# A change to a kernel

A Trainium2 kernel in Tile for eight cores. Each change is traced through the code before it is run; then its result is given, and at the end why.

## The inputs

From the reference program:

~~~python
kernel_name = 'mk_adaln_d2_jaxref_r8_0ebbdf'
~~~

The reference program's inputs, by name, type and shape, before any split over the cores:

~~~text
L0_attn_x: bfloat16 [8, 512, 128]
L0_attn_w_qkv: bfloat16 [384, 128]
L0_attn_w_out: bfloat16 [128, 128]
L0_attn_b_out: bfloat16 [128]
L0_ffn_gate_w: bfloat16 [8, 128]
L0_ffn_w1: bfloat16 [8, 128, 352]
L0_ffn_w2: bfloat16 [8, 352, 128]
L0_ffn_w3: bfloat16 [8, 128, 352]
L0_ffn_sw1: bfloat16 [128, 192]
L0_ffn_sw2: bfloat16 [192, 128]
L0_ffn_sw3: bfloat16 [128, 192]
L0_c: bfloat16 [8, 128]
L0_wmod: bfloat16 [128, 768]
L1_attn_wq_lat: bfloat16 [128, 32]
L1_attn_wk_lat: bfloat16 [128, 32]
L1_attn_wv_lat: bfloat16 [128, 32]
L1_attn_wq_heads: bfloat16 [32, 128]
L1_attn_wk_heads: bfloat16 [32, 128]
L1_attn_wv_heads: bfloat16 [32, 128]
L1_attn_w_proj: bfloat16 [128, 128]
L1_attn_b_proj: bfloat16 [128]
L1_ffn_Wr: bfloat16 [128, 8]
L1_ffn_W1: bfloat16 [8, 128, 128]
L1_ffn_W2: bfloat16 [8, 128, 128]
L1_c: bfloat16 [8, 128]
L1_wmod: bfloat16 [128, 768]
~~~

## The kernel

This version passes the check below. Parts that the changes do not touch are left out, as marked.

~~~python
import concourse.bass as bass
import concourse.tile as tile
from concourse import mybir
BF = mybir.dt.bfloat16
F32 = mybir.dt.float32
FR = mybir.dt.float32r
U32 = mybir.dt.uint32
I32 = mybir.dt.int32
AF = mybir.ActivationFunctionType
ALU = mybir.AluOpType
AX = mybir.AxisListType
ENG = mybir.EngineType
# ... lines 13 to 19 left out
        "L1_c": (ax, None),
    }
# ... lines 22 to 28 stand in the diff
        tc.psum_pool(name="ps", bufs=2) as pp,
        nc.allow_low_precision("bf16 matmul operands"),
        nc.allow_non_contiguous_dma("small parameter loads"),
    ):
        made = {}
        def W(name, shape, dt=BF):
            if name not in made:
                made[name] = wp.tile(shape, dt, name=name)
            return made[name]
        def T(name, shape, dt=BF, bufs=2):
# ... lines 39 to 46 stand in the diff
        wmod = [W(f"wmod{i}", [128, 768]) for i in range(2)]
        xin = ins["L0_attn_x"][0].rearrange("(t p) d -> p t d", p=128)
        S.preload_act_table_set("natural_log_exp_and_others")
        nc.sync.dma_start(out=x0[:, 0:2], in_=xin[:, 0:2])
# ... lines 51 to 65 left out
        sw2 = W("sw2", [128, 2, 128])
# ... lines 67 to 69 left out
        w2b = W("w2b", [96, 8, 128])
        fw1 = W("fw1", [128, 8, 128])
        fw2 = W("fw2", [128, 8, 128])
# ... lines 73 to 90 left out
        wr = W("wr", [128, 8])
# ... lines 92 to 99 left out
        G.affine_select(out=ident[:], in_=onesq[:], pattern=[[1, 128]], base=0,
                        channel_multiplier=-1, compare_op=ALU.is_equal, fill=0.0)
# ... lines 102 to 125 left out
        half = W("half", [128, 16], F32)
# ... lines 127 to 130 left out
        G.affine_select(out=cmask[:], in_=onesq[:], pattern=[[1, 128]], base=0,
                        channel_multiplier=-1, compare_op=ALU.is_ge, fill=0.0)
        G.memset(wpad[1][:], 0.0)
        G.memset(va[1][:, :, :, 8:9], 1.0)
        G.memset(sw1[:, 192:256], 0.0)
# ... lines 136 to 141 stand in the diff
        def silu_c(L):
            ng = W(f"ng{L}", [128, 1], F32)
            V.tensor_scalar(ng[:], cc[:, L:L + 1], -1.0, 80.0, op0=ALU.mult, op1=ALU.min)
# ... lines 145 to 151 left out
            mps = scratch()
            for i in range(6):
                P.matmul(mps[:, i:i + 1], wmod[L][:, i * 128:(i + 1) * 128], sc[:, L:L + 1], start=True, stop=True)
            yield
# ... lines 156 to 163 stand in the diff
            rs = T("rs", [128, 2], F32)[:, 0:nt]
            for t in range(nt):
                V.bn_stats(st[:, t, :], xt[:, t, :])
# ... lines 167 to 169 left out
            if on_act:
                S.activation(rs, mv[:, 0:nt, 1], AF.Ln, bias=epsb[:])
                S.activation(rs, rs, AF.Exp, scale=-0.5)
            else:
# ... lines 174 to 180 stand in the diff
                V.tensor_scalar(xh[:, t, :], xt[:, t, :], mv[:, t, 0:1], rs[:, t:t + 1],
                                op0=ALU.subtract, op1=ALU.mult)
            yield
# ... lines 184 to 191 stand in the diff
            if s == 0:
                cp(wpad[L][:, 0, :, 0:16].rearrange("p h (c d) -> p h c d", c=2),
                   w.unsqueeze(2).to_broadcast([128, 16, 2, 8]))
            else:
                cp(wpad[L][:, 1, :, 0:8], w)
        def values(L, hT, t0, on_act=False):
            vps = scratch()
            for t in range(2):
                P.matmul(vps[:, t * 128:(t + 1) * 128], hT[:, t * 128:(t + 1) * 128], wvT[L][:], start=True, stop=True)
# ... lines 201 to 206 stand in the diff
        def qk_tokens(L, hT, t0, qk, g0, ng, shift, k_act=False):
            lo = t0 * 128
            pk, pq = scratch()[:, 0:256 * ng], scratch()[:, 0:256 * ng]
            for s, p in ((1, pk), (0, pq)):
                for i in range(ng):
                    P.matmul(p[:, i * 256:i * 256 + 256], wgrp(L, s, g0 + i), hT, start=True, stop=True)
            yield
            dq, dk = (qk[s][:, g0:g0 + ng, lo:lo + 256] for s in range(2))
            r = lambda a: a.rearrange("p (a b) -> p a b", a=ng)
# ... lines 216 to 225 stand in the diff
            if k_act:
# ... lines 227 to 236 stand in the diff
                V.memset(z[:], 0.0)
                nk = 4 if L == 0 else t + 1
                for h in range(16):
                    g, j = divmod(h, 4)
                    r = slice(32 * j, 32 * j + 8)
                    s = scratch()
                    P.matmul(s[:, 0:nk * 128], qk[0][r, g, t * 128:t * 128 + 128], qk[1][r, g, 0:nk * 128],
                             start=True, stop=True)
# ... lines 245 to 255 stand in the diff
            n = nt * 128
            ls = lst[:, 4 * L + t0:4 * L + t0 + nt, :]
            V.tensor_scalar(ls, o[:, :, :, 8], 1e-37, None, op0=ALU.max)
            rc = T("rc", [128, 2, 16], F32)
            V.reciprocal(rc[:, 0:nt], ls)
            yield
# ... lines 262 to 267 stand in the diff
                P.transpose(tp[:, t * 128:(t + 1) * 128], on[:, t, :], ident[:])
# ... lines 269 to 274 stand in the diff
            for t in range(nt):
                P.matmul(y[:, t * 128:(t + 1) * 128], oT[:, t * 128:(t + 1) * 128], wo,
# ... lines 277 to 282 stand in the diff
            for t in range(nt):
                P.matmul(lg[:, t * 8:(t + 1) * 8], hT[:, t * 128:(t + 1) * 128], gT, start=True, stop=True)
            if inside:
                inside()
# ... lines 287 to 292 stand in the diff
            ss = T("ss", [128, 2], F32)[:, 0:nt]
            for t in range(nt):
                V.max(v8[:, t, :], ls[:, t, :])
            V.tensor_tensor(ex, ls, v8[:, :, 0:1].to_broadcast([128, nt, 8]), op=ALU.subtract)
# ... lines 297 to 323 left out
        def scaled(hT, cb, nt, xs, *experts):
            n = nt * 128
            ne = 512 // n
            for e in experts or range(0, 8, ne):
                p = scratch()
                for k in range(ne):
                    for t in range(nt):
                        P.matmul(p[:, k * n + t * 128:k * n + t * 128 + 128],
                                 cb[:, t, e + k:e + k + 1].to_broadcast([128, 128]), ident[:], start=True, stop=True)
# ... lines 333 to 341 stand in the diff
            n = nt * 128
            ne = 512 // n
            y = open_acc(n)
            for e in range(0, 8, ne):
                s = scratch()
                for k in range(ne):
                    P.matmul(s[:, k * n:(k + 1) * n], fw1[:, e + k, :], xs[:, e + k, :], start=True, stop=True)
                yield
# ... lines 350 to 355 stand in the diff
                for k in range(ne):
                    for t in range(nt):
                        P.matmul(y[:, t * 128:t * 128 + 128], q[:, k * n + t * 128:k * n + t * 128 + 128],
# ... lines 359 to 364 stand in the diff
            q = W(f"ql{i}", [128, 1024])
            r = W(f"rl{i}", [128, 1024])
            hid = []
            def hidden():
                for b in range(2):
                    hid.append(scratch())
                    for k in range(4):
                        P.matmul(hid[b][:, k * 128:(k + 1) * 128], fw1[:, 4 * b + k, :], hT, start=True, stop=True)
            def relu(b):
                sl = slice(512 * b, 512 * b + 512)
                if on_act:
# ... lines 376 to 381 stand in the diff
            rt = route(hT, 1, wr[:], "exp", cf[:], hidden)
            for k, _ in enumerate(rt):
# ... lines 384 to 387 left out
            ac = W(f"ac{i}", [128, 2, 128], F32)
            for b in range(2):
# ... lines 390 to 394 left out
                for k in range(4):
                    a = ac[:, k % 2, :]
                    yk, ck = y[:, k * 128:(k + 1) * 128], cf[:, 0, 4 * b + k:4 * b + k + 1]
                    if b == 0 and k == 1:
                        V.tensor_scalar(a, yk, ck, None, op0=ALU.mult)
                    else:
# ... lines 401 to 406 stand in the diff
        class Job:
# ... lines 408 to 415 stand in the diff
            def pe1(self):
                g, j0 = divmod(self.pr, 2)
                q0 = self.q0
                self.s = s = big()
                for kk in range(2):
                    kt = 2 * self.u + kk
                    for a in range(2):
                        r = slice(64 * j0 + 32 * a, 64 * j0 + 32 * a + 32)
                        P.matmul(s[:, a * 512 + kk * 256:a * 512 + kk * 256 + 256],
                                 qk0[1][r, g, kt * 128:(kt + 1) * 128], qk0[0][r, g, q0 * 128:q0 * 128 + 256],
                                 start=True, stop=True)
# ... lines 427 to 432 stand in the diff
                    for t in range(2):
                        for kk in range(2):
                            c0 = a * 512 + kk * 256 + t * 128
                            h = 2 * self.pr + a
                            P.matmul(o[:, t, h, :], self.p[:, c0:c0 + 128], va[0][:, 2 * self.u + kk, h, :],
                                     start=False, stop=self.u == 1 and kk == 1, skip_group_check=True)
        def open_o(box, nt):
            box.append(open_acc(144 * nt).rearrange("p (t h d) -> p t h d", t=nt, d=9))
        class Attn1(Job):
            def __init__(self, q0, nt, pr, box, safe):
                self.q0, self.nt, self.pr, self.box, self.safe = q0, nt, pr, box, safe
                self.blocks, c = [], 0
                for kt in range(q0 + nt):
                    f = max(kt, q0)
                    self.blocks.append((kt, c, f))
                    c += (q0 + nt - f) * 128
                self.c = c
            def pe1(self):
                g, j0 = divmod(self.pr, 2)
                self.s = s = big()
                for kt, c0, f in self.blocks:
                    w = (self.q0 + self.nt - f) * 128
                    for a in range(2):
                        r = slice(64 * j0 + 32 * a, 64 * j0 + 32 * a + 32)
                        P.matmul(s[:, a * 512 + c0:a * 512 + c0 + w], qk1[1][r, g, kt * 128:(kt + 1) * 128],
                                 qk1[0][r, g, f * 128:f * 128 + w], start=True, stop=True)
# ... lines 459 to 462 left out
            def act(self):
                if self.safe:
                    for a in range(2):
                        dv = self.diag(self.s)[:, a]
                        V.tensor_tensor(dv, dv, nmask[:].unsqueeze(1).to_broadcast([128, self.nt, 128]), op=ALU.add)
# ... lines 468 to 473 stand in the diff
                    eng = G if self.q0 == 3 and self.pr < 7 else V
                    eng.tensor_tensor(dv, dv, cmask[:].unsqueeze(1).unsqueeze(1).to_broadcast([128, 2, self.nt, 128]),
                                      op=ALU.mult)
            def pe2(self):
                o, nt, q0 = self.box[0], self.nt, self.q0
                for a in range(2):
                    for t in range(nt):
                        bl = [b for b in self.blocks if b[2] <= q0 + t]
                        for i, (kt, c0, f) in enumerate(bl):
                            cc0 = a * 512 + c0 + (q0 + t - f) * 128
                            P.matmul(o[:, t, 2 * self.pr + a, :], self.p[:, cc0:cc0 + 128], va[1][:, kt, 2 * self.pr + a, :],
                                     start=False, stop=i == len(bl) - 1, skip_group_check=True)
        class Ffn0(Job):
            def __init__(self, rows, chunks, split, box, i):
                self.rows, self.chunks, self.split, self.box, self.i, self.last = rows, chunks, split, box, i, i == 12
            def pe1(self):
                r = self.rows
                if self.i % 3 == 2:
                    self.s1, self.s3 = scratch(), scratch()
                else:
                    s = big()
                    self.s1, self.s3 = s[:, 0:512], s[:, 512:1024]
                for i, (a, _, _, h, _) in enumerate(self.chunks):
# ... lines 497 to 502 stand in the diff
                S.activation(self.sl[0:r], self.s1[0:r], AF.Silu)
# ... lines 504 to 509 stand in the diff
                if self.split:
# ... lines 511 to 516 stand in the diff
                    for t in range(2):
                        P.matmul(y[:, t * 128:t * 128 + 128], self.g[0:r, i * 256 + t * 128:i * 256 + t * 128 + 128], c[4],
                                 start=False, stop=self.last and i == 1, skip_group_check=True)
        def ffn0_jobs(hT, xs, box, splits):
            todo = [(128, [(sw1[:, c * 128:c * 128 + 128], sw3[:, c * 128:c * 128 + 128], hT, hT, sw2[:, c, :])
                           for c in range(2)])]
            for e in range(0, 8, 2):
                for k in range(2):
                    todo.append((128, [(w1[:, e + k, c * 128:(c + 1) * 128], w3[:, e + k, c * 128:(c + 1) * 128],
                                        xs[:, e + k, :], hT, w2a[:, 8 * c + e + k, :]) for c in range(2)]))
                todo.append((96, [(w1[:, e + k, 256:352], w3[:, e + k, 256:352], xs[:, e + k, :], hT, w2b[:, e + k, :])
                                  for k in range(2)]))
# ... lines 529 to 594 stand in the diff
        gB = W("gB", [128, 4, 128], F32)
        def prep0():
            tps = scratch(BF)
            for i in (1, 0, 2):
                P.transpose(tps[:, i * 128:(i + 1) * 128], wqkv[:, i, :], ident[:])
            yield
# ... lines 601 to 606 stand in the diff
            for L in range(2):
                for i, k in enumerate((2, 5)):
                    P.matmul(gps[:, (2 * L + i) * 128:(2 * L + i + 1) * 128],
# ... lines 610 to 613 left out
            gbf = gB[:].rearrange("p a b -> p (a b)")
# ... lines 615 to 643 stand in the diff
            P.transpose(tp3[0:96, 128:256], wlat[:].rearrange("p a b -> p (a b)"), ident[:])
            yield
# ... lines 646 to 651 stand in the diff
                r = slice(32 * i, 32 * i + 32)
                P.matmul(p[:, 0:128], latT[r, :], whd[r, :], start=True, stop=True)
                yield
                if i < 2:
# ... lines 656 to 661 stand in the diff
        xc = W("xc", [128, 4, 128], F32)
        yo1 = W("yo1", [128, 384])
        yo2 = W("yo2", [128, 130])
        qk0 = [W(f"qk0{s}", [128, 4, 512], FR) for s in range(2)]
# ... lines 666 to 668 left out
        xs0 = [W(f"xs0{i}", [128, 8, 256]) for i in range(2)]
        xs1 = [W("xs10", [128, 8, 256])]
        def layers(safe, early_send=None):
            sh0, sh1 = ("max", "max") if safe else ("self", "none")
            hT = [W(f"hTa{i}", [128, 256], FR) for i in range(2)]
            h1 = [W(f"h1{i}", [128, 256]) for i in range(2)]
# ... lines 675 to 765 stand in the diff
                yield from project(1, o[0], t0, nt, wos[1][:], bo[1], xb[:, t0:t0 + nt, :], xc[:, t0:t0 + nt, :])
                yield from layer_norm(xc[:, t0:t0 + nt, :], nt, modc[:, 1, 4:5], modc[:, 1, 3:4], h4[i][:], on_act)
                if i:
# ... lines 769 to 802 stand in the diff
        def check(sl, col):
# ... lines 804 to 815 left out
        def gather(ev, yo):
            with tc.collective(replica_groups=groups, shared_outs=[ev[:]], sems=1) as col:
                (recv,) = col.sems
                inc = col.remote_dma_broadcast_einops(ev[:], yo[:], remote_sem=recv, repeat="R p f -> S p R f")
# ... lines 820 to 838 left out
        with tc.tile_critical(name="flag", done={(rd, 5): [flag]}):
            val = nc.values_load(flag[0:1, 0:1], min_val=0, max_val=1)
            for eng in (nc.sync, S, P, V, G):
                eng.sem_inc(rd, 1)
# ... lines 843 to 855 left out
~~~

## The check

Each version is built for the chip and then run in the instruction-level simulator with its race detector on. The run must end, and the outputs must be finite and agree with the reference within bounds. A version can fail by a data race, a semaphore race, a deadlock, NaN or inf, wrong values, a read of memory that it has not written, or a refusal by the build. The simulator fills memory that was never written with NaN and refuses most reads of bytes that still belong to an earlier tile. Tile gives a tile its slot at its first write; tiles of one tag take their slots in the order in which the code first writes them, while other ready work may be reordered; a deadlock over slots is found when the kernel is built.

## Change 1, to the kernel above

~~~diff
--- before.py
+++ after.py
@@ -22,7 +22,44 @@
 def kernel(tc: tile.TileContext, ins: dict, outs: list) -> None:
     nc = tc.nc
     out = outs[0]
-    V, S, P, G = nc.vector, nc.scalar, nc.tensor, nc.gpsimd
+    clock = {"V": 0.0, "S": 0.0, "P": 0.0, "G": 0.0}
+    state = {"rec": None, "pe": 1.2, "act": None}
+    def cost(e, name, args, kw):
+        o = kw.get("out", args[0])
+        n = 1
+        for d in o.shape[1:]:
+            n *= d
+        if e == "P":
+            src = kw.get("rhs", args[2]) if name == "matmul" else args[1]
+            c = n / state["pe"] * (4 if src.dtype == F32 else 1)
+            return c / 2 if name == "matmul" and src.shape[0] == 32 else max(c, 27)
+        if e == "S":
+            f = args[2] if name == "activation" else AF.Copy
+            load = 0
+            if f in (AF.Silu, AF.Exp, AF.Ln) and (f == AF.Silu) != state["act"]:
+                state["act"], load = f == AF.Silu, 1283
+            return load + 55 + 0.833 * n
+        ins_ = [a for a in list(args[1:]) + list(kw.values()) if hasattr(a, "dtype") and hasattr(a, "shape")]
+        if e == "G":
+            if kw.get("op") == ALU.pow:
+                return 320 + 165 * n
+            return 60 + n * (2.1 if name == "tensor_tensor" else 1.1)
+        psum = any("PSUM" in str(a.space) for a in ins_)
+        if psum or name in ("bn_stats", "scalar_tensor_tensor", "select") or any(a.dtype in (F32, FR) and len(ins_) > 1 for a in ins_):
+            return 65 + 1.04 * n + (60 if n < 64 else 0)
+        return 125 if n < 64 else 70 + 0.53 * n
+    class Eng:
+        def __init__(self, key, eng):
+            self.key, self.eng = key, eng
+        def __getattr__(self, name):
+            f = getattr(self.eng, name)
+            def call(*args, **kw):
+                if state["rec"] is not None:
+                    state["rec"].append((self.key, name, f, args, kw))
+                    return None
+                return f(*args, **kw)
+            return call
+    V, S, P, G = Eng("V", nc.vector), Eng("S", nc.scalar), Eng("P", nc.tensor), Eng("G", nc.gpsimd)
     with (
         tc.sbuf_pool(name="w", bufs=1) as wp,
         tc.sbuf_pool(name="a", bufs=2) as ap_,
@@ -39,8 +76,17 @@
             return ap_.tile(shape, dt, name=name, tag=name, bufs=bufs)
         def PS(name="m", shape=(128, 512), dt=F32):
             return pp.tile(list(shape), dt, name=name, tag=name, bufs={"m": 4, "s": 2}[name])
+        want = {"m": 0, "s": 0}
+        left = {"m": 4, "s": 2}
+        avail = {"m": [0.0] * 4, "s": [0.0] * 2}
         def big():
+            want["s"] += 1
             return PS("s", (128, 1024))
+        def free(tag, n=1):
+            if state["rec"] is not None:
+                state["rec"].append(("free", tag, None, (n,), {}))
+            else:
+                left[tag] += n
         x0 = W("x0", [128, 4, 128])
         wqkv = W("wqkv", [128, 3, 128])
         cc = W("cc", [128, 2])
@@ -136,6 +182,7 @@
         G.memset(sw3[:, 192:256], 0.0)
         G.memset(sw2[64:128, 1, :], 0.0)
         def scratch(dt=F32):
+            want["m"] += 1
             return PS("m", (128, 512 if dt == F32 else 1024), dt)[:, 0:512]
         sc = W("sc", [128, 2])
         modc = W("modc", [128, 2, 6], F32)
@@ -156,8 +203,8 @@
             V.tensor_copy(modc[:, L, :], mps[:, 0:6])
             V.tensor_scalar(modc[:, L].rearrange("p (a b) -> p a b", b=3)[:, :, 1],
                             mps[:, 0:6].rearrange("p (a b) -> p a b", b=3)[:, :, 1], 1.0, None, op0=ALU.add)
-        def layer_norm(xt, nt, scale, shift, hT, on_act):
-            full = hT.dtype == FR
+            free("m")
+        def norm_rows(xt, nt, full, on_act, box):
             dt = F32 if full else BF
             st = T("st", [128, 2, 6], F32)
             mv = T("mv", [128, 2, 2], F32)
@@ -174,7 +221,6 @@
                 ve = T("ve", [128, 2], F32)
                 G.tensor_scalar(ve[:, 0:nt], mv[:, 0:nt, 1], EPS, None, op0=ALU.add)
                 G.tensor_tensor(rs, ve[:, 0:nt], mhalf[:, 0:nt], op=ALU.pow)
-                yield
             yield
             xh = T("xhf" if full else "xh", [128, 2, 128], dt)
             for t in range(nt):
@@ -184,8 +230,17 @@
             tp = scratch(dt)
             for t in range(nt):
                 P.transpose(tp[:, t * 128:(t + 1) * 128], xh[:, t, :], (identf if full else ident)[:])
-            yield
-            V.tensor_scalar(hT, tp[:, 0:nt * 128], scale, shift, op0=ALU.mult, op1=ALU.add)
+            box.append(tp)
+        def norm_mod(box, nt, scale, shift, hT):
+            V.tensor_scalar(hT, box[0][:, 0:nt * 128], scale, shift, op0=ALU.mult, op1=ALU.add)
+            free("m")
+            return
+            yield
+        def layer_norm(xt, nt, scale, shift, hT, on_act):
+            box = []
+            yield from norm_rows(xt, nt, False, on_act, box)
+            yield
+            yield from norm_mod(box, nt, scale, shift, hT)
             yield
         def pad(L, s, w, cp):
             w = w.rearrange("p (h d) -> p h d", d=8)
@@ -201,6 +256,7 @@
             yield
             (S.copy if on_act else V.tensor_copy)(va[L][:, t0:t0 + 2, :, 0:8],
                                                   vps[:, 0:256].rearrange("p (t h d) -> p t h d", t=2, d=8))
+            free("m")
             yield
         def wgrp(L, s, g):
             return wpad[L][:, s, 4 * g:4 * g + 4, :].rearrange("p a b -> p (a b)")
@@ -216,10 +272,11 @@
             if shift == "none":
                 (S.copy if k_act else V.tensor_copy)(dk, r(pk))
                 V.tensor_copy(dq, r(pq))
-                yield
+                free("m", 2)
                 return
             if shift == "max":
                 V.tensor_scalar(dq, r(pq), rowq[:], None, op0=ALU.mult)
+                free("m")
             else:
                 f = T("f", [128, 512], F32)[:, 0:256 * ng]
                 V.tensor_scalar(f, pq, rows[:], rowq[:], op0=ALU.mult, op1=ALU.add)
@@ -227,10 +284,11 @@
                 S.activation(dk, r(pk), AF.Identity, bias=rown[:])
             else:
                 V.tensor_scalar(dk, r(pk), rown[:], None, op0=ALU.add)
+            free("m")
             if shift == "self":
                 yield
                 V.tensor_tensor(dq, r(f), r(pq), op=ALU.mult)
-            yield
+                free("m")
         def true_max(L, qk, tiles):
             for t in tiles:
                 z = T("z", [128, 4, 128], F32, bufs=1)
@@ -245,11 +303,14 @@
                     if L == 1:
                         V.tensor_tensor(s[:, t * 128:t * 128 + 128], s[:, t * 128:t * 128 + 128], nmaskq[:], op=ALU.add)
                     V.tensor_reduce(z[:, g, 32 * j + 8:32 * j + 9], s[:, 0:nk * 128], axis=AX.X, op=ALU.max)
+                    free("m")
+                    yield
                 zt = scratch()
                 for g in range(4):
                     P.transpose(zt[:, g * 128:(g + 1) * 128], z[:, g, :], identf[:])
                 d = qk[0][:, :, t * 128:t * 128 + 128]
                 V.tensor_tensor(d, d, zt.rearrange("p (a b) -> p a b", a=4), op=ALU.add)
+                free("m")
                 yield
         lst = W("lst", [128, 8, 16], F32)
         def project(L, o, t0, nt, wo, bo, xin, xout):
@@ -262,6 +323,7 @@
             on = T("on", [128, 2, 128])
             V.tensor_tensor(on[:, 0:nt].rearrange("p t (h d) -> p t h d", d=8), o[:, :, :, 0:8],
                             rc[:, 0:nt].unsqueeze(3).to_broadcast([128, nt, 16, 8]), op=ALU.mult)
+            free("m")
             yield
             tp = scratch(BF)
             for t in range(nt):
@@ -269,6 +331,7 @@
             yield
             oT = T("oT", [128, 256])
             V.tensor_copy(oT[:, 0:n], tp[:, 0:n])
+            free("m")
             yield
             y = scratch()
             P.matmul(y[:, 0:n], orow[:], bo[:, 0:n], start=True, stop=False, skip_group_check=True)
@@ -277,6 +340,7 @@
                          start=False, stop=t == nt - 1, skip_group_check=True)
             yield
             V.tensor_tensor(xout, y[:, 0:n].rearrange("p (t d) -> p t d", d=128), xin, op=ALU.add)
+            free("m")
             yield
         def route(hT, nt, gT, exp_on, out, inside=None):
             lg = scratch()
@@ -287,6 +351,7 @@
             yield
             ls = T("ls", [128, 2, 8], F32)[:, 0:nt]
             V.tensor_copy(ls, lg[:, 0:nt * 8].rearrange("p (a b) -> p a b", b=8))
+            free("m")
             v8 = T("v8", [128, 2, 8], F32)[:, 0:nt]
             ix = T("ix", [128, 2, 8], U32)[:, 0:nt]
             ex = T("ex", [128, 2, 8], F32)[:, 0:nt]
@@ -333,9 +398,10 @@
                 yield
                 V.tensor_tensor(xs[:, e:e + ne, :], hT.unsqueeze(1).to_broadcast([128, ne, n]),
                                 p.rearrange("p (a b) -> p a b", a=ne), op=ALU.mult)
+                free("m")
                 yield
         def open_acc(n):
-            y = PS()[:, 0:n]
+            y = scratch()[:, 0:n]
             P.matmul(y, orow[:], zrow[:, 0:n], start=True, stop=False, skip_group_check=True)
             return y
         def ffn1(xs, nt, xin, xout):
@@ -350,6 +416,7 @@
                 q = T("q", [128, 512])
                 r = T("r", [128, 512])
                 S.activation(r[:], s[:], AF.Relu)
+                free("m")
                 yield
                 (V if e % 4 else G).tensor_tensor(q[:], r[:], r[:], op=ALU.mult)
                 yield
@@ -359,6 +426,7 @@
                                  fw2[:, e + k, :], start=False, stop=e + k == 7, skip_group_check=True)
             yield
             V.tensor_tensor(xout, y.rearrange("p (t d) -> p t d", d=128), xin, op=ALU.add)
+            free("m")
             yield
         def ffn1_one(i, hT, xin, xout, on_act):
             cf = W(f"cf{i}", [128, 1, 8], F32)
@@ -376,6 +444,7 @@
                     S.activation(r[:, sl], hid[b], AF.Relu)
                 else:
                     V.tensor_scalar(r[:, sl], hid[b], 0.0, None, op0=ALU.max)
+                free("m")
             def square(b):
                 sl = slice(512 * b, 512 * b + 512)
                 (V if b == 0 and on_act else G).tensor_tensor(q[:, sl], r[:, sl], r[:, sl], op=ALU.mult)
@@ -401,6 +470,7 @@
                         V.scalar_tensor_tensor(a, yk, ck, xin if b == 0 and k == 0 else a, op0=ALU.mult, op1=ALU.add)
                     if k == 1:
                         yield
+                free("m")
                 yield
             V.tensor_tensor(xout, ac[:, 0, :], ac[:, 1, :], op=ALU.add)
             yield
@@ -408,8 +478,18 @@
             need = ()
             begin = None
             after = None
-            def dve(self):
-                pass
+            dve = None
+            def run(self):
+                if self.begin:
+                    self.begin()
+                self.pe1()
+                yield
+                self.act()
+                yield
+                if self.dve:
+                    self.dve()
+                    yield
+                self.pe2()
         class Attn0(Job):
             def __init__(self, q0, u, pr, box):
                 self.q0, self.u, self.pr, self.box = q0, u, pr, box
@@ -427,6 +507,7 @@
             def act(self):
                 self.p = T("p", [128, 1024], bufs=4)
                 S.activation(self.p[:], self.s[:], AF.Exp, scale=128 ** -0.5)
+                free("s")
             def pe2(self):
                 o = self.box[0]
                 for a in range(2):
@@ -468,6 +549,7 @@
                 self.p = T("p", [128, 1024], bufs=4)
                 S.activation(self.p[:].rearrange("p (a b) -> p a b", a=2)[:, :, 0:self.c],
                              self.s[:].rearrange("p (a b) -> p a b", a=2)[:, :, 0:self.c], AF.Exp, scale=8 ** -0.5)
+                free("s")
             def dve(self):
                 if not self.safe:
                     dv = self.diag(self.p)
@@ -497,6 +579,8 @@
                     P.matmul(self.s1[0:r, i * 256:(i + 1) * 256], a, h, start=True, stop=True)
                 for i, (_, b, xe, _, _) in enumerate(self.chunks):
                     P.matmul(self.s3[0:r, i * 256:(i + 1) * 256], b, xe, start=True, stop=True)
+            def give(self):
+                free("m", 2) if self.i % 3 == 2 else free("s")
             def act(self):
                 r = self.rows
                 self.sl = T("sl", [128, 512], bufs=3)
@@ -504,6 +588,7 @@
                 if self.split:
                     self.h3 = T("h3c", [128, 512], bufs=3)
                     S.activation(self.h3[0:r], self.s3[0:r], AF.Copy)
+                    self.give()
             def dve(self):
                 r = self.rows
                 self.g = T("gg", [128, 512], bufs=4)
@@ -511,6 +596,7 @@
                     G.tensor_tensor(self.g[0:r], self.sl[0:r], self.h3[0:r], op=ALU.mult)
                 else:
                     V.tensor_tensor(self.g[0:r], self.sl[0:r], self.s3[0:r], op=ALU.mult)
+                    self.give()
             def pe2(self):
                 y, r = self.box[0], self.rows
                 for i, c in enumerate(self.chunks):
@@ -529,66 +615,66 @@
             jobs = [Ffn0(r, ch, i in splits, box, i) for i, (r, ch) in enumerate(todo)]
             jobs[0].begin = lambda: box.append(open_acc(256))
             return jobs
-        class Chain:
-            def __init__(self, *gens):
-                self.g = (x for gen in gens for x in gen)
-                self.done = False
-            def step(self):
-                if not self.done:
+        class Stream:
+            def __init__(self, gen, prio, deps=(), at=0.0, after=None, pe=None):
+                self.gen, self.prio, self.deps, self.ready, self.after, self.pe = gen, prio, list(deps), at, after, pe
+                self.ops, self.done, self.last = None, False, False
+                streams.append(self)
+            def peek(self):
+                if self.ops is None:
+                    state["rec"] = self.ops = []
+                    want["m"] = want["s"] = 0
                     try:
-                        next(self.g)
+                        next(self.gen)
                     except StopIteration:
-                        self.done = True
-            def drain(self):
-                while not self.done:
-                    self.step()
-        lanes = [[], []]
-        slots = ["ab", "a"]
-        def bg(place):
-            for lane, at in zip(lanes, slots):
-                if place in at:
-                    while lane and lane[0].done:
-                        lane.pop(0)
-                    if lane:
-                        lane[0].step()
-        def push(lane, *gens):
-            c = Chain(*gens)
-            lanes[lane].append(c)
-            return c
-        def finish(c):
-            for lane in lanes:
-                if c in lane:
-                    while not c.done:
-                        lane[0].drain()
-                        lane.pop(0)
-            c.drain()
-        def call(f):
-            f()
-            return
-            yield
-        def start(j):
-            for c in j.need:
-                finish(c() if callable(c) else c)
-            if j.begin:
-                j.begin()
-            j.pe1()
-        def drive(jobs):
-            start(jobs[0])
-            for k, j in enumerate(jobs):
-                if k + 1 < len(jobs):
-                    start(jobs[k + 1])
-                j.act()
-                bg("a")
-                j.dve()
-                bg("b")
-                if k:
-                    jobs[k - 1].pe2()
-                    if jobs[k - 1].after:
-                        jobs[k - 1].after()
-                bg("c")
-            jobs[-1].pe2()
-            if jobs[-1].after:
-                jobs[-1].after()
+                        self.last = True
+                    state["rec"] = None
+                    self.want = dict(want)
+            def start_time(self):
+                for d in self.deps:
+                    if not d.done:
+                        return None
+                if self.deps:
+                    self.ready = max([self.ready] + [d.ready for d in self.deps])
+                    self.deps = []
+                self.peek()
+                t = self.ready
+                for tag, n in self.want.items():
+                    if n > left[tag]:
+                        return None
+                    if n:
+                        t = max(t, sorted(avail[tag])[n - 1])
+                for o in self.ops:
+                    if o[0] != "free":
+                        return max(t, clock[o[0]])
+                return t
+            def issue(self, t):
+                for tag, n in self.want.items():
+                    left[tag] -= n
+                    avail[tag] = sorted(avail[tag])[n:]
+                end, prev = t, None
+                if self.pe:
+                    state["pe"] = self.pe
+                for e, name, f, args, kw in self.ops:
+                    if e == "free":
+                        left[name] += args[0]
+                        avail[name] += [end] * args[0]
+                        continue
+                    f(*args, **kw)
+                    b = max(t, clock[e])
+                    if prev not in (None, e) and prev != "P":
+                        b = max(b, end + 120)
+                    prev = e
+                    clock[e] = b + cost(e, name, args, kw)
+                    end = max(end, clock[e])
+                self.ready = end + 150
+                self.ops = None
+                if self.last:
+                    self.done = True
+                    streams.remove(self)
+                    if self.after:
+                        self.after()
+        streams = []
         wos = [W(f"wos{i}", [128, 128]) for i in range(2)]
         bos = [W(f"bos{i}", [1, 2, 128]) for i in range(2)]
         gT = W("gT", [128, 8])
@@ -601,6 +687,7 @@
             pad(0, 1, tps[:, 128:256], S.copy)
             pad(0, 0, tps[:, 0:128], S.copy)
             S.copy(wvT[0][:], tps[:, 256:384])
+            free("m")
             yield
         def prep_gates():
             gps = scratch()
@@ -615,29 +702,36 @@
             V.tensor_scalar(gsg[:], gps, 0.0, -0.5, op0=ALU.is_ge, op1=ALU.add)
             yield
             V.scalar_tensor_tensor(gbf, gsg[:], 4.0, gps, op0=ALU.mult, op1=ALU.mult)
+            free("m")
             yield
             V.scalar_tensor_tensor(gbf, gbf, 0.5, gsg[:], op0=ALU.max, op1=ALU.mult)
             tp2 = scratch(BF)
             P.transpose(tp2[:, 0:128], wout[:], ident[:])
             yield
             V.tensor_tensor(wos[0][:], gB[:, 0, :], tp2[:, 0:128], op=ALU.mult)
+            free("m")
             for L in range(2):
                 V.tensor_tensor(bos[L][:], gB[0:1, 2 * L, :].unsqueeze(1).to_broadcast([1, 2, 128]),
                                 brow[:, L, :].unsqueeze(1).to_broadcast([1, 2, 128]), op=ALU.mult)
             yield
             G.tensor_tensor(wos[1][:], gB[:, 2, :], wproj[:], op=ALU.mult)
-            gbc = lambda p, r, n: gB[0:p, r, :].unsqueeze(1).to_broadcast([p, n, 128])
-            V.tensor_tensor(sw2[:], sw2[:], gbc(128, 1, 2), op=ALU.mult)
-            yield
+            yield
+            for e in range(0, 8, 4):
+                G.tensor_tensor(w2b[:, e:e + 4], w2b[:, e:e + 4], gbc(96, 1, 4), op=ALU.mult)
+                yield
+            G.tensor_tensor(sw2[:], sw2[:], gbc(128, 1, 2), op=ALU.mult)
+            yield
+            for e in range(0, 8, 4):
+                G.tensor_tensor(fw2[:, e:e + 4], fw2[:, e:e + 4], gbc(128, 3, 4), op=ALU.mult)
+                yield
+        def gbc(p, r, n):
+            return gB[0:p, r, :].unsqueeze(1).to_broadcast([p, n, 128])
+        def prep_fold():
             for e in range(0, 8, 4):
                 for c in (0, 8):
                     V.tensor_tensor(w2a[:, c + e:c + e + 4], w2a[:, c + e:c + e + 4], gbc(128, 1, 4), op=ALU.mult)
                     yield
-                V.tensor_tensor(w2b[:, e:e + 4], w2b[:, e:e + 4], gbc(96, 1, 4), op=ALU.mult)
-                yield
-            for e in range(0, 8, 4):
-                G.tensor_tensor(fw2[:, e:e + 4], fw2[:, e:e + 4], gbc(128, 3, 4), op=ALU.mult)
-                yield
+                    yield
         def prep1():
             tp3 = scratch(BF)
             P.transpose(tp3[:, 0:8], gw[:], ident[0:8, 0:8])
@@ -646,6 +740,7 @@
             V.tensor_copy(gT[:], tp3[:, 0:8])
             latT = W("latT", [96, 128])
             V.tensor_copy(latT[:], tp3[0:96, 128:256])
+            free("m")
             yield
             for i in range(3):
                 p = scratch()
@@ -656,6 +751,7 @@
                     pad(1, i, p[:, 0:128], V.tensor_copy)
                 else:
                     V.tensor_copy(wvT[1][:], p[:, 0:128])
+                free("m")
                 yield
         xa = W("xa", [128, 4, 128], F32)
         xb = W("xb", [128, 4, 128], F32)
@@ -675,91 +771,80 @@
             h3 = [W(f"h3{i}", [128, 256]) for i in range(2)]
             h4 = [W(f"h4{i}", [128, 256 if i == 0 else 128]) for i in range(3)]
             c0 = [W(f"c0{i}", [128, 2, 8]) for i in range(2)]
-            cf = [W("cf0", [128, 2, 8], F32)]
-            c1 = [W("c10", [128, 2, 8])]
+            cf = W("cf0", [128, 2, 8], F32)
+            c1 = W("c10", [128, 2, 8])
             bo = [b[:].rearrange("p a b -> p (a b)") for b in bos]
             pair = lambda x, hf: x[:, 2 * hf:2 * hf + 2, :]
-            done = {}
-            for lane in lanes:
-                lane.clear()
-            def norm0(hf):
-                return layer_norm(pair(x0, hf), 2, modc[:, 0, 1:2], modc[:, 0, 0:1], hT[hf][:], hf == 0)
+            oA, oB, yA, yB, o1, o2, o3 = [], [], [], [], [], [], []
+            state["act"] = None
+            for e in clock:
+                clock[e] = 0.0
+            clock["V"] = 0.0 if safe else 1800.0
+            A = [Attn0(0, u, pr, oA) for u in range(2) for pr in range(8)]
+            B = [Attn0(2, u, pr, oB) for u in range(2) for pr in range(8)]
+            FA = ffn0_jobs(h1[0][:], xs0[0], yA, (2, 4, 6, 8, 10, 12))
+            FB = ffn0_jobs(h1[1][:], xs0[1], yB, (3, 6, 9, 12))
+            C = [Attn1(0, 2, pr, o1, safe) for pr in range(8)]
+            D = [Attn1(2, 1, pr, o2, safe) for pr in range(8)]
+            E = [Attn1(3, 1, pr, o3, safe) for pr in range(8)]
+            for js, box, n in ((A, oA, 2), (B, oB, 2), (C, o1, 2), (D, o2, 1), (E, o3, 1)):
+                js[0].begin = lambda box=box, n=n: open_o(box, n)
+            jobs = A + B + FA + FB + C + D + E
             def qk0g(hf, g, n, k_act=False):
                 return qk_tokens(0, hT[hf][:], 2 * hf, qk0, g, n, sh0, k_act)
-            def setrate(a, b):
-                slots[:] = [a, b]
+            new = Stream
+            pre = [] if safe else [new(silu_c(0), 0, at=2900.0), new(prep0(), 1, at=3400.0)]
+            nb = [[], []]
+            n0, n1 = (new(norm_mod(nb[hf], 2, modc[:, 0, 1:2], modc[:, 0, 0:1], hT[hf][:]), 0,
+                          [new(norm_rows(pair(x0, hf), 2, True, True, nb[hf]), 2 * hf, at=(2700.0, 4300.0)[hf])] + pre[:1])
+                      for hf in range(2))
+            g00 = new(qk0g(0, 0, 1, not safe), 0, [n0] + pre[1:])
+            g01 = new(qk0g(0, 1, 1), 1, [n0, g00])
+            v0 = new(values(0, hT[0][:], 0, not safe), 1, [n0] + pre[1:])
+            g02 = new(qk0g(0, 2, 2), 1, [g01])
+            g10 = new(qk0g(1, 0, 2), 1, [n1, g02])
+            v1 = new(values(0, hT[1][:], 2), 1, [n1, v0])
+            g12 = new(qk0g(1, 2, 2), 1, [g10])
             if safe:
-                Chain(norm0(0), norm0(1), *[x for hf in range(2) for x in (values(0, hT[hf][:], 2 * hf), qk0g(hf, 0, 2), qk0g(hf, 2, 2))],
-                      true_max(0, qk0, range(4))).drain()
+                tm = new(true_max(0, qk0, range(4)), 1, [g12, v0, v1])
+                A[0].need = [tm]
+                prep = fold = None
             else:
-                a, b, c = Chain(norm0(0)), Chain(silu_c(0)), Chain(prep0())
-                for x in (b, a, b, a, c, b, c, b, a, b, a, c):
-                    x.step()
-                for x in (a, b, c):
-                    x.drain()
-                Chain(qk0g(0, 0, 1, True)).drain()
-                Chain(values(0, hT[0][:], 0, True)).drain()
-            oA, oB, yA, yB, o1, o2, o3 = [], [], [], [], [], [], []
-            A = [Attn0(0, u, pr, oA) for u in range(2) for pr in range(8)]
-            B = [Attn0(2, u, pr, oB) for u in range(2) for pr in range(8)]
-            A[0].begin = lambda: open_o(oA, 2)
-            B[0].begin = lambda: open_o(oB, 2)
-            if not safe:
-                setrate("ab", "c")
-                g1 = Chain(qk0g(0, 1, 1))
-                g1.step()
-                lanes[0].append(g1)
-                A[2].need = [g1]
-                A[4].need = [push(0, qk0g(0, 2, 2))]
-                A[8].need = [push(0, norm0(1), qk0g(1, 0, 2), values(0, hT[1][:], 2))]
-                A[12].need = [push(0, qk0g(1, 2, 2))]
-                push(0, silu_c(1), prep_gates(), prep1())
-            def chain0(hf, o):
-                key = "xy"[hf]
-                done[key] = push(1, project(0, o[0], 2 * hf, 2, wos[0][:], bo[0], pair(x0, hf), pair(xa, hf)),
-                                 layer_norm(pair(xa, hf), 2, modc[:, 0, 4:5], modc[:, 0, 3:4], h1[hf][:], False))
-                push(1, route(h1[hf][:], 2, gT[:], "tanh" if hf else "exp", c0[hf][:]))
-                for e in range(0, 8, 2):
-                    done[key, e] = push(1, scaled(h1[hf][:], c0[hf], 2, xs0[hf], e))
-            def after_A():
-                setrate("c", "ac")
-                chain0(0, oA)
-            def after_B():
-                setrate("", "ac")
-                chain0(1, oB)
-            A[15].after, B[15].after = after_A, after_B
-            B[0].need = [lambda: Chain()] if safe else []
-            FA = ffn0_jobs(h1[0][:], xs0[0], yA, (2, 4, 6, 8, 10, 12))
-            FB = ffn0_jobs(h1[1][:], xs0[1], yB, (3, 6, 9, 12))
-            for key, F in (("x", FA), ("y", FB)):
-                F[0].need = [lambda key=key: done[key]]
-                for i in range(1, 13):
-                    F[i].need = [lambda k=(key, (i - 1) // 3 * 2): done[k]]
+                A[0].need = [g00, v0]
+                A[2].need, A[4].need, A[8].need, A[12].need = [g01], [g02], [g10, v1], [g12]
+                s1 = new(silu_c(1), 3, [g12])
+                prep = new(prep_gates(), 3, [s1])
+                fold = new(prep_fold(), 3, [prep])
+                p1 = new(prep1(), 3, [g12])
+            def after_attn0(hf, o):
+                def f():
+                    a = new(project(0, o[0], 2 * hf, 2, wos[0][:], bo[0], pair(x0, hf), pair(xa, hf)), 0,
+                            [] if safe else [prep], at=jend(hf * 16 + 15))
+                    b = new(layer_norm(pair(xa, hf), 2, modc[:, 0, 4:5], modc[:, 0, 3:4], h1[hf][:], False), 0, [a])
+                    c = new(route(h1[hf][:], 2, gT[:], "tanh" if hf else "exp", c0[hf][:]), 0, [b] if safe else [b, p1])
+                    F = FB if hf else FA
+                    F[0].need = [b] if safe else [b, fold]
+                    for e in range(0, 8, 2):
+                        c = new(scaled(h1[hf][:], c0[hf], 2, xs0[hf], e), 0, [c])
+                        for i in range(1 + 3 * e // 2, 4 + 3 * e // 2):
+                            F[i].need = [c]
+                return f
             def chain1(hf, y):
                 V.tensor_tensor(pair(xb, hf), y[0].rearrange("p (t d) -> p t d", d=128), pair(xa, hf), op=ALU.add)
+                free("m")
                 yield
                 yield from layer_norm(pair(xb, hf), 2, modc[:, 1, 1:2], modc[:, 1, 0:1], h3[hf][:], False)
                 for g in (0, 2):
                     yield from qk_tokens(1, h3[hf][:], 2 * hf, qk1, g, 2, sh1)
+                    yield
                 yield from values(1, h3[hf][:], 2 * hf)
                 if safe:
+                    yield
                     yield from true_max(1, qk1, (2 * hf, 2 * hf + 1))
-            def after_FA():
-                done["l0"] = push(1, chain1(0, yA))
-            def after_FB():
-                setrate("bc", "abc")
-                done["l1"] = push(1, chain1(1, yB))
-            FA[12].after, FB[12].after = after_FA, after_FB
-            C = [Attn1(0, 2, pr, o1, safe) for pr in range(8)]
-            D = [Attn1(2, 1, pr, o2, safe) for pr in range(8)]
-            E = [Attn1(3, 1, pr, o3, safe) for pr in range(8)]
-            def begin_C():
-                open_o(o1, 2)
-            C[0].begin = begin_C
-            D[0].begin = lambda: open_o(o2, 1)
-            E[0].begin = lambda: open_o(o3, 1)
-            C[0].need = [lambda: done["l0"]]
-            D[0].need = [lambda: done["l1"]]
+            def after_ffn0(hf, y):
+                def f():
+                    (D if hf else C)[0].need = [new(chain1(hf, y), 0, at=jend(32 + 13 * hf + 12))]
+                return f
             def y1(t0, nt):
                 return yo1[:, t0 * 128:(t0 + nt) * 128].rearrange("p (t d) -> p t d", d=128)
             def chain2(i, t0, nt, o, on_act):
@@ -769,34 +854,62 @@
                     dst = yo2[:, 0:128] if i == 2 else yo1[:, 256:384]
                     yield from ffn1_one(i, h4[i][:], xc[:, t0, :], dst, on_act)
                 else:
-                    yield from route(h4[i][:], nt, wr[:], "exp", cf[i][:])
-                    G.tensor_tensor(c1[i][:], cf[i][:], half[:, 0:nt * 8].rearrange("p (a b) -> p a b", b=8), op=ALU.pow)
+                    yield from route(h4[i][:], nt, wr[:], "exp", cf[:])
+                    G.tensor_tensor(c1[:], cf[:], half[:, 0:nt * 8].rearrange("p (a b) -> p a b", b=8), op=ALU.pow)
                     yield
-                    yield
-                    yield from scaled(h4[i][:], c1[i], nt, xs1[i][:])
+                    yield from scaled(h4[i][:], c1, nt, xs1[i][:])
                     yield from ffn1(xs1[i], nt, xc[:, t0:t0 + nt, :], y1(t0, nt))
-            def after_C():
-                push(1, chain2(0, 0, 2, o1, False))
-            def after_D():
-                push(0, chain2(1, 2, 1, o2, False))
-            C[7].after, D[7].after = after_C, after_D
-            drive(A + B + FA + FB + C + D + E)
-            fin = Chain(chain2(2, 3, 1, o3, True))
-            while not fin.done:
-                fin.step()
-                for lane in lanes:
-                    while lane and lane[0].done:
-                        lane.pop(0)
-                    if lane:
-                        lane[0].step()
-                if early_send and not lanes[0] and not lanes[1]:
+            count = []
+            def sent():
+                count.append(1)
+                if len(count) == 2 and early_send:
                     early_send()
-                    early_send = None
-            for lane in lanes:
-                for c in list(lane):
-                    c.drain()
-            if early_send:
-                early_send()
+            A[15].after, B[15].after = after_attn0(0, oA), after_attn0(1, oB)
+            FA[12].after, FB[12].after = after_ffn0(0, yA), after_ffn0(1, yB)
+            C[7].after = lambda: new(chain2(0, 0, 2, o1, False), 2, at=jend(65), after=sent)
+            D[7].after = lambda: new(chain2(1, 2, 1, o2, False), 1, at=jend(73), after=sent)
+            E[7].after = lambda: new(chain2(2, 3, 1, o3, True), 0, at=jend(81))
+            ends = {}
+            def jend(k):
+                return ends.get(k, 0.0)
+            nxt = [0]
+            active = []
+            def admit():
+                while nxt[0] < len(jobs):
+                    k = nxt[0]
+                    if active and not active[-1].began:
+                        return
+                    j = jobs[k]
+                    boundary = {16: 0, 32: 15, 45: 31, 58: 44, 66: 57, 74: 65}
+                    if k in boundary and boundary[k] and boundary[k] not in ends:
+                        return
+                    if any(not n.done for n in j.need):
+                        return
+                    def fin(k=k, j=j):
+                        ends[k] = active_by[k].ready
+                        if j.after:
+                            j.after()
+                    ffn = isinstance(j, Ffn0)
+                    st = new(j.run(), 1, list(j.need), after=fin, pe=2.0 if ffn else 1.2)
+                    st.ready = max([0.0] + [n.ready for n in j.need])
+                    st.began = False
+                    active_by[k] = st
+                    active.append(st)
+                    nxt[0] += 1
+            active_by = {}
+            while streams or nxt[0] < len(jobs):
+                admit()
+                best = None
+                for s in list(streams):
+                    t = s.start_time()
+                    if t is not None:
+                        key = (t + 100 * s.prio, s.prio)
+                        if best is None or key < best[0]:
+                            best = (key, s, t)
+                if best is None:
+                    raise RuntimeError(f"stuck {nxt} {len(streams)} {left} {[(x.prio, x.want if x.ops is not None else None) for x in streams]}")
+                best[1].began = True
+                best[1].issue(best[2])
         ev1 = W("ev1", [128, 8, 384])
         ev2 = W("ev2", [128, 8, 130])
         okt = W("okt", [128, 128], F32)
~~~

### Trace

1. Hunks, in order.
- `Eng` wrappers replace the raw engines. With `state["rec"]` set, a call is stored instead of emitted.
- `want/left/avail` count PSUM tags `m` (4 slots) and `s` (2 slots). `free` is placed after last readers.
- `layer_norm` splits into `norm_rows` and `norm_mod`. `values`, `qk_tokens`, `project`, `route`, `scaled`, `ffn1` and `ffn1_one` gain `free`.
- `true_max` gains a `yield` per head. Its tile `z` is `[128, 4, 128]` F32 with `bufs=1`.
- `Job.run` becomes a generator. `p`, `sl`, `h3c` and `gg` keep 4, 3, 3 and 4 slots.
- `Chain`, lanes and `drive` give way to `Stream` and a loop that issues by estimated time.
- `prep_gates` moves the `w2b`, `sw2` and `fw2` folds to G; `w2a` goes to `prep_fold`.
- `layers` builds streams with dependencies. `early_send` runs when two chains have ended.

2. Does recording lose or repeat an instruction? `peek` runs one `next(self.gen)` while calls are appended, and `issue` executes them once, then sets `self.ops = None`. A stream that stops sets `last`, and its final ops still issue. Bound methods such as `S.copy` pass through `call`. Nothing is lost.

3. Are the new operands legal? The moved folds, such as `G.tensor_tensor(w2b...)`, read `w2b` and `gB`, both made by `W` in SBUF, so GpSimd's exclusion from PSUM is not touched. `wos[0]`, which reads `tp2` in PSUM, stays on V. Legal.

4. Are folded weights written before use? `project` for layer 0 depends on `prep`; `F[0].need = [b, fold]`, and `fold` depends on `prep`. So `sw2`, `w2b`, `w2a` and `fw2` are emitted before the first FFN job. `route` depends on `p1`, so `wvT[1]` and `wpad[1]` precede `chain1`. The safe run sets `prep = fold = None`; it would rely on a fast run before it, and the caller is left out.

5. Is the PSUM count balanced? `qk_tokens` takes two: "none" frees two; "max" frees one plus one; "self" frees one after k and one after the product. `Ffn0` gives back two `m` or one `s`. `open_acc` now goes through `scratch`, so it counts, and `project`, `chain1` and `ffn1` free it. In the tail, `o3`, the `ffn1` accumulator and a route wanting 3 could collide, but that route waits whole, and the accumulator's owner still finds a slot. The counts close.

6. Can a last job finish ahead of an earlier one? `after` fires when job 15's own `pe2` is issued, not when all sixteen are. For Attn0, every exp is on S in order and costs 55 + 0.833·1024 = 908 ns, so `pe2` follows in order. For E, jobs 0 to 6 mask on G (60 + 2.1·256 = 598 ns) and job 7 on V. A G operation of 1135 ns ahead of E6 could put E7's `pe2` first. For `project` also to read `o3` too soon, G would have to run about 1000 ns behind at E6. Possible, not shown.

7. Which small tags can now be held by two streams at once? The old lanes ran one chain after another; streams interleave step by step. The narrowest tag is `z`, `bufs=1`. In layer 0 of the safe run there is one user, `tm`, covering four tiles in sequence: closed. In layer 1 there are two: `yield from true_max(1, qk1, (2 * hf, 2 * hf + 1))` inside `chain1(0)` and `chain1(1)`. No dependency joins them: `new(chain1(hf, y), 0, at=jend(...))` carries no `deps`.

8. Do they overlap by the code's own clock? Zero is the end of FA.
- `chain1(0)`: an add (about 330), a layer norm on G with pow (320 + 165·2 = 650, plus the rest, near 3000), two `qk_tokens` (about 2000 each) and values (about 1000). It enters `true_max` near 8 µs.
- One head step: V add of 128 PSUM columns, 65 + 133 = 198; reduce is costed by its output, n = 1, so 126; then `end + 150`. That is about 475 ns. Two tiles of 16 heads take about 15 µs, ending near 24 µs or later.
- FB: 13 silus of 482 plus 4 copies of 482 on S give about 8 µs; PE gives about 10 µs. So `chain1(1)` begins near 10 or 11 µs and reaches its own `true_max` near 18 or 19 µs.

So the second stream's `V.memset(z[:], 0.0)` is issued while the first is roughly a third into tile t=1. The estimates are rough, but the margin is about 5 µs, and work shared on V stretches the first stream too.

9. What happens with one `z` slot? Call the first stream's tile z1 and the second's z2. z2's first write must wait for z1's release, which follows z1's four transposes, after all its heads. Each head of stream 2 writes an `m` tile by matmul, then `V.tensor_reduce(z[:, g, ...])` into z2 reads it. That reduce needs z2's memset, so each stream-2 `m` tile stays held.

Emission alternates: both streams have prio 0 and equal step cost, and `free("m")` in the model returns the slot as soon as the step is issued. `left` knows only PSUM, so `z` is invisible to it. First writes of tag `m` run s1, s2, s1, s2. After four s2 tiles, all four slots belong to stream 2. The next s1 matmul of z1 finds no slot; z1 cannot finish; z2 cannot be written; the s2 tiles are not released. With about 10 heads of z1 left, four s2 tiles come well before its end.

10. Could reordering dissolve it? Other ready work may pass the blocked memset, so stream 1's reduces on V still run. But the `m` tiles are first written in code order, and the fifth wait remains circular. Escape would need the overlap to be under about four heads, or none.

11. Do the other shared tags do the same? `rs`, `ls`, `on` and `xh` have two slots, and up to three chains meet in the tail. They hold PSUM only briefly, so a cycle is less direct. `p` with four slots is released by PE operations that need no new `p`.

12. Weighing. The strongest finding is the cycle between the single `z` slot and the four `m` slots in the safe layer 1, met when the kernel is built, hence before any value is computed. It depends on the clock's overlap, which the estimate favours. Second is early reading of `o3`. The forecast is a slot deadlock at build.

Verdict before the run: it deadlocks (chance of passing: 30 in 100).

### Result

The version deadlocked.

~~~text
concourse.bass_interp.DeadlockException: Deadlock detected!
Tile z_3734 (needed by I-3736, InstMemset from kernel.py::663) is waiting for a slot of tag 'z' (without tag= or offset=, a tile's tag is its name) of pool 'a' (bufs=1); all of that tag's slots are held by z_3713.
Tile m_3760 (needed by I-3765, InstMatmult from kernel.py::663) is waiting for a slot of tag 'm' (without tag= or offset=, a tile's tag is its name) of pool 'ps' (bufs=4); all of that tag's slots are held by m_3735, m_3740, m_3748, m_3756.
If the tiles on a line above must be live at the same time, raise bufs= for their tag or give some of them another tag.
Core 0, ins I-3739, InstTensorReduce from kernel.py::663 deadlocked waiting for instruction I-3736, InstMemset from kernel.py::663 to complete in instruction I-3739
Core 0, ins I-3747, InstTensorReduce from kernel.py::663 deadlocked waiting for instruction I-3736, InstMemset from kernel.py::663 to complete in instruction I-3747
Core 0, ins I-3770, InstTensorTensor from kernel.py::663 deadlo
~~~

## Trying a fix

Steps 7 to 9 found this fault: z_3713 holds the one z slot and z_3734 waits in I-3736; m_3735, m_3740, m_3748 and m_3756 fill tag m, so m_3760 for I-3765 cannot start. The two safe `chain1` streams need an order; a second z slot would cost SBUF.

~~~diff
--- before.py
+++ after.py
@@ -844,5 +844,6 @@
             def after_ffn0(hf, y):
                 def f():
-                    (D if hf else C)[0].need = [new(chain1(hf, y), 0, at=jend(32 + 13 * hf + 12))]
+                    deps = C[0].need if hf and safe else ()
+                    (D if hf else C)[0].need = [new(chain1(hf, y), 0, deps, at=jend(32 + 13 * hf + 12))]
                 return f
             def y1(t0, nt):
~~~

`C[0].need` holds the first `chain1` stream once FA[12] has ended, so in the safe run the second z is first written after all steps of the first stream. yB then keeps one m slot longer, leaving three: enough for the head tiles and, with o1 open, for the pair in `qk_tokens`. The early read of o3 from step 6 and a collision of small tags in the tail may still show. Chance of passing: 70 in 100.

The patched version passed the check.

The run confirms that joining the two safe `chain1` streams removes the slot deadlock, and the simulator run then passes; the patched version was not run on a chip. The patch cures the fault for the check but adds more order than needed: only the two `true_max` parts share `z`, yet the layer norm, `qk_tokens` and `values` of the second stream now wait too. It gives up that overlap in the safe run. The early read of o3 did not show.

## Why change 1 failed

Tiles of one tag share its slots, and a later tile's first write waits for a release when all of that tag's slots are held; the message states this for `z` and `m`. `left` counts only `m` and `s`, so the scheduling loop cannot see `z`.

The kernel before the change had `bufs=1` too. There `true_max` yielded only after a whole tile, and both `chain1` chains sat in lane 1, run one after the other.

On a chip. The build stops while the instructions are being ordered, so no program exists and nothing reaches a chip.

The trace in hindsight. The forecast of a slot deadlock was right. Steps 7 and 9 decided it. Step 8's "about 475 ns" holds by the code's clock: in `issue` an operation that follows one on P is not held to its end (`prev != "P"`), so the matmul, 64 or 128 ns at the 2.0 set by FFN jobs if `qk1`, whose declaration is left out, is not F32, runs beside the 198 + 126 on V. Step 1 is false on `fw2`: its fold was on G before the change, and only those of `w2b` and `sw2` moved there. Step 4's remark on the safe run rested on left-out lines. The result settles step 10's doubt: the reordering did not dissolve the cycle. Step 6's possible early read of `o3` was not settled by the deadlock; the patched version keeps those lines and passed the check.

To carry over. When a scheduler begins to interleave generators that used to run one after another, check every tag that two of them use, those with `bufs=1` first, for more tiles live at once than it has slots, and check whether the scheduler counts that tag's slots as it counts PSUM's.
